# A change to a kernel

A Trainium2 kernel in raw Bass. Each change is traced through the code before it is run; then its result is given, and at the end why.

## The inputs

From the reference program:

~~~python
kernel_name = 'mk_adj_resnorm_d4_adj_r2_29c656'
~~~

The reference program's inputs, by name, type and shape:

~~~text
x: float32 [16, 512, 128]
adj: float32 [512, 512]
L0_gnn_w3_w: float32 [128, 256]
L0_gnn_w3_b: float32 [128]
L0_gnn_u3_w: float32 [128, 128]
L0_gnn_u3_b: float32 [128]
L0_gnn_w4_w: float32 [128, 256]
L0_gnn_w4_b: float32 [128]
L0_gnn_w5_w: float32 [128, 256]
L0_gnn_w5_b: float32 [128]
L0_gnn_u5_w: float32 [128, 128]
L0_gnn_u5_b: float32 [128]
L1_gnn_Theta1: float32 [640, 128]
L1_gnn_bias: float32 [128]
L2_gnn_q: float32 [128, 128]
L2_gnn_k: float32 [128, 128]
L2_gnn_v: float32 [128, 128]
L3_gnn_Ws: float32 [3, 128, 128]
L3_gnn_bias: float32 [128]
~~~

## The kernel

This version passes the check below. Parts that the changes do not touch are left out, as marked.

~~~python
from contextlib import ExitStack
import concourse.bass as bass
from concourse import mybir
F32 = mybir.dt.float32
F32R = mybir.dt.float32r
ALU = mybir.AluOpType
ACT = mybir.ActivationFunctionType
AX_X = mybir.AxisListType.X
P = 128
LANES = 4
STEPS = 5
EPS = 1e-5
STAGES = [("X0", 0)]
for step in range(STEPS):
    STAGES += [("A", 0), ("R", 0), ("U", 0), ("T", 0) if step < STEPS - 1 else ("TL", 0)]
STAGES += [("XA", 1), ("Y", 1), ("YT", 1), ("Z", 1), ("ZT", 1)]
STAGES += [("X2", 2), ("G", 2), ("S", 0), ("S", 1), ("S", 2), ("S", 3), ("O", 2), ("V", 2), ("VT", 2)]
STAGES += [("XA", 3), ("Y", 3), ("YT", 3), ("Z", 3), ("ZT3", 3)]
J = len(STAGES)
W = 3 * 0.216
NORM = [
    ("norm summed", "dve", 0.60, "summed", "bank0"),
    ("norm stats", "dve", 0.81, "stats", "summed"),
    ("norm moments", "dve", 0.37, "moments", "stats"),
    ("norm var_eps", "pool", 0.15, "var_eps", "moments"),
    ("norm neg_mean", "pool", 0.15, "neg_mean", "moments"),
    ("norm rstd", "pool", 0.96, "rstd", "var_eps"),
    ("norm shift", "pool", 0.15, "shift", "neg_mean rstd"),
    ("norm normed", "act", 1.55, "normed", "shift"),
]
NORM_SPLIT = [
    ("norm n_hi", "act", 0.52, "n_hi", "normed"),
    ("norm n_lo", "pool", 1.23, "n_lo", "n_hi"),
]
OPS = {
# ... lines 36 to 107 left out
GIVEN = {op[3]: {kind for kind in OPS for o in OPS[kind] if o[3] == op[3]}
         for ops in OPS.values() for op in ops if op[3]}
NORMS = 4
def given(signal, j):
    return sum(1 for kind, _ in STAGES[:max(j + 1, 0)] if kind in GIVEN[signal])
C_ALL = range(4)
LATE = {}
# ... lines 115 to 136 left out
LATE_FOR = {("XA hi", 1): [("adj lo", c) for c in C_ALL], ("Y t", 1): [("weights lo", 0)],
            ("XA hi", 3): [("lap lo", c) for c in C_ALL]}
LATE_FOR.update({("S masked", c): [("adjT", c)] for c in C_ALL})
DEADLINE = (0.0, 4.0, 8.0, 15.0)
START = (0.0, 4.0, 8.0, 15.0)
TURN = 240.0
HOP = {"pe": 0.28, "act": 0.20, "dve": 0.16, "pool": 0.17, "dma": 0.0}
URGENT = {}
def play(nodes, urgency, start):
    after = {key: [] for key in nodes}
    waits, at, begun = {}, {}, {}
    free = dict.fromkeys(HOP, 0.0)
    ready = {e: set() for e in HOP}
    for key, (e, _, before) in nodes.items():
        before = [b for b in before if b in nodes]
# ... lines 152 to 156 left out
    def choice(e):
        return min(((round(max(free[e], at[key]), 6), round(urgency[key], 6), e, str(key), key) for key in ready[e]),
                   default=None)
# ... lines 160 to 181 left out
    for i, ((name, engine, us, gives, needs), j) in enumerate(ops):
# ... lines 183 to 210 left out
    def parts(begun_before):
        return {(lane, 0, i) for lane in range(LANES) for i in range(n)
                if (begun[lane, b, i] - origin >= period) == begun_before}
    first = {key: nodes[key] for key in parts(False)}
    for key, (engine, us, before) in first.items():
        (name, *_), j = ops[key[2]]
        wanted = LATE_FOR.get((name, STAGES[j][1]), [])
        first[key] = (engine, us, before + wanted)
# ... lines 219 to 225 left out
    first = play(first, urgency, start)
    final = play({key: nodes[key] for key in parts(True)}, urgency, {})
    def entries(times, engine):
        order = sorted((t, key) for key, t in times.items()
                       if (LATE[key] if len(key) == 2 else nodes[key])[0] == engine)
        return [key if len(key) == 2 else (ops[key[2]][0][0], ops[key[2]][1], key[0], int(key in late_part))
                for _, key in order]
# ... lines 233 to 237 left out
    def __init__(self, j, period, begun_before):
        self.j, self.period, self.begun_before = j, period, begun_before
        self.first = isinstance(period, int) and period == begun_before
    def upto(self, signal, j):
        return self.batches(given(signal, J - 1), given(signal, j))
    def now(self, signal):
        return self.upto(signal, self.j)
    def before(self, signal):
        return self.upto(signal, self.j - 1)
    def batches(self, each, more):
        assert (self.period if isinstance(self.period, int) else 1) * each + more - self.begun_before * each >= 1
        return self.period * each + (more - self.begun_before * each)
    def row(self, k):
        return self.period * LANES + (k - self.begun_before * LANES)
def schedule(engine, groups, order, emit, emit_late=None):
    def run(entries, period):
        for entry in entries:
            if len(entry) == 2:
                emit_late(*entry)
            else:
                op, j, lane, begun_before = entry
                emit(op, *STAGES[j], lane, At(j, period, begun_before))
    first, middle, final = order
# ... lines 261 to 264 left out
def resnorm_gnn(nc, x, adj, w3_w, w3_b, u3_w, u3_b, w4_w, w4_b, w5_w, w5_b, u5_w, u5_b,
                theta, bias1, q_w, k_w, v_w, ws, bias3, out):
    B, N, D = x.shape
    assert D == P and N % P == 0 and B % LANES == 0
    C = N // P
    GROUPS = B // LANES
    order = timetable()
    SCORE = 1.0 / (8.0 * float(D) ** 0.5)
    with ExitStack() as ctx:
        def sb(name, shape, dt=F32):
            return ctx.enter_context(nc.sbuf_tensor(name, shape, dt))
        def sem(name):
            return ctx.enter_context(nc.semaphore(name))
        def lanes(name, shape, dt=F32):
            return [sb(f"{name}{k}", shape, dt) for k in range(LANES)]
        At_f = sb("At_f", [P, C, N])
        A_f = sb("A_f", [P, C, N])
# ... lines 282 to 285 left out
        adjT_hi, adjT_lo = sb("adjT_hi", [P, C, N], F32R), sb("adjT_lo", [P, C, N], F32R)
        lapT_hi, lapT_lo = sb("lapT_hi", [P, C, N], F32R), sb("lapT_lo", [P, C, N], F32R)
        W4, W34, W5, U3, U5H, QK, T0, T1, T2, VV, L0, L1, L2 = range(13)
        NW = 13
        w_hi, w_lo = sb("w_hi", [P, NW, P], F32R), sb("w_lo", [P, NW, P], F32R)
        ident = sb("ident", [P, P])
        ones = sb("ones", [P, P])
        cols = sb("cols", [P, 16])
        bias = sb("bias", [P, 4])
        BR, BZ, BV = range(3)
        neg_half = sb("neg_half", [P, C])
        eps = sb("eps", [P, C])
        zeros = sb("zeros", [P, N])
        deg = sb("deg", [P, 7, C])
        x_in = lanes("x_in", [P, C, P])
        x_nat = lanes("x_nat", [P, C, P])
        n_hi, n_lo = lanes("n_hi", [P, C, P], F32R), lanes("n_lo", [P, C, P], F32R)
        hT = lanes("hT", [P, N])
        t_hi, t_lo = lanes("t_hi", [P, N], F32R), lanes("t_lo", [P, N], F32R)
        m_hi, m_lo = lanes("m_hi", [P, N], F32R), lanes("m_lo", [P, N], F32R)
        q_hi, q_lo = lanes("q_hi", [P, N], F32R), lanes("q_lo", [P, N], F32R)
        r_buf, z_buf, v_buf = lanes("r_buf", [P, N]), lanes("z_buf", [P, N]), lanes("v_buf", [P, N])
        stats = lanes("stats", [P, C, 6])
        moments = lanes("moments", [P, C, 2])
        rstd = lanes("rstd", [P, 4, C])
        recip = lanes("recip", [P, C])
        bank0 = [ctx.enter_context(nc.psum_tensor(f"bank0_{k}", [P, N], F32)) for k in range(LANES)]
        bank1 = [ctx.enter_context(nc.psum_tensor(f"bank1_{k}", [P, N], F32)) for k in range(LANES)]
        sig = {s: [sem(f"{s}_{k}") for k in range(LANES)] for s in GIVEN}
        loaded = [sem(f"loaded_{k}") for k in range(LANES)]
        x_nat_free = [sem(f"x_nat_free_{k}") for k in range(LANES)]
        adj_loaded, w_loaded = sem("adj_loaded"), sem("w_loaded")
        bias_loaded, late_loaded = sem("bias_loaded"), sem("late_loaded")
        ident_ready, consts_ready = sem("ident_ready"), sem("consts_ready")
        w_summed, w_turned = sem("w_summed"), sem("w_turned")
        qk_copied, qk_product = sem("qk_copied"), sem("qk_product")
        w_hi_ready, w_lo_ready = sem("w_hi_ready"), sem("w_lo_ready")
        adj_turned = sem("adj_turned")
        adjT_hi_ready, adjT_lo_ready = sem("adjT_hi_ready"), sem("adjT_lo_ready")
        bias_steps = sem("bias_steps")
        adj_hi_ready, adj_lo_ready = sem("adj_hi_ready"), sem("adj_lo_ready")
        adjT_ready = sem("adjT_ready")
        late_w_steps = sem("late_w_steps")
        diag_cleared = sem("diag_cleared")
        dinv_steps, pow_ready = sem("dinv_steps"), sem("pow_ready")
        DEGREES, IS_POSITIVE, SAFE_PARTS, IS_SAFE, HAS_DINV, HAS_NEGATIVE = C, C + 1, C + 3, C + 4, C + 5, C + 6
# ... lines 332 to 338 left out
        qkT = v_buf[1]
        DEG, POSITIVE, ZERO, SAFE, POW, DINV, NEG_DINV = range(7)
        dinv_dram = nc.dram_tensor("dinv_scratch", (N,), F32, kind="Internal").ap()
        adj_rows = adj.rearrange("(c p) n -> p c n", p=P)
        x_rows = x.rearrange("b (c p) d -> b p c d", p=P)
        out_rows = out.rearrange("b (c p) d -> b p c d", p=P)
        block = ctx.enter_context(nc.Block())
        @block.sync
        def _(sp):
            for c in range(C):
                sp.dma_start(A_f[:, c, :], adj_rows[:, c, :]).then_inc(adj_loaded, 16)
            for k in range(LANES):
                sp.dma_start(x_in[k][:], x_rows[k]).then_inc(loaded[k], 16)
            sp.dma_start(late_raw[:, 0:5, :], theta.rearrange("(t f) o -> f t o", f=P)).then_inc(late_loaded, 16)
            sp.dma_start(late_raw[:, 5:8, :], ws.rearrange("k f o -> f k o")).then_inc(late_loaded, 16)
            sp.dma_start(late_raw[:, 8, :], v_w).then_inc(late_loaded, 16)
            sp.wait_ge(dinv_steps, HAS_DINV)
            sp.dma_start(dinv_dram.rearrange("(p c) -> p c", c=C), deg[:, DINV, :]).then_inc(dinv_moved, 16)
            sp.wait_ge(dinv_moved, 16)
            sp.dma_start(dinv_row[:].rearrange("q p c -> q (p c)"), dinv_dram.partition_broadcast(P)).then_inc(dinv_moved, 16)
            with sp.Fori(0, GROUPS - 1) as g:
                for k in range(LANES):
                    sp.wait_ge(sig["summed"][k], g * NORMS + 1)
                    src = x_rows[bass.ds(g * LANES + (k + LANES), 1)].rearrange("a p c d -> (a p) c d")
                    sp.dma_start(x_in[k][:], src).then_inc(loaded[k], 16)
            for k in range(LANES):
                sp.wait_ge(x_nat_free[k], 16 * GROUPS)
        @block.tensor
        def _(pe):
            def three(dst, st_hi, st_lo, mv_hi, mv_lo, start, stop, shared=False):
                pe.matmul(dst, st_hi, mv_hi, start=start, stop=False, skip_group_check=shared)
                pe.matmul(dst, st_hi, mv_lo, start=False, stop=False, skip_group_check=shared)
                return pe.matmul(dst, st_lo, mv_hi, start=False, stop=stop, skip_group_check=shared)
            pe.wait_ge(ident_ready, 1)
            pe.wait_ge(w_loaded, 16 * 7)
            for n, src in enumerate([u5_raw, q_raw, k_raw]):
                mm = pe.transpose(bank1[1][:, n * P:(n + 1) * P], src, ident[:])
            mm.then_inc(w_turned, 1)
            pe.wait_ge(w_summed, 4)
            for n, src in enumerate([w_sum[:, 0:P], w_sum[:, P:2 * P], w_sum[:, 2 * P:3 * P], u3_raw]):
                mm = pe.transpose(bank1[0][:, n * P:(n + 1) * P], src, ident[:])
            mm.then_inc(w_turned, 1)
            pe.wait_ge(qk_copied, 1)
            pe.matmul(bank1[2][:, 0:P], qkT[:, 0:P], qkT[:, P:2 * P], start=True, stop=True).then_inc(qk_product, 1)
            for c in range(C):
                for r in range(C):
                    if c == 0:
                        pe.wait_ge(adj_loaded, 16 * C)
                    mm = pe.transpose(bank0[c][:, r * P:(r + 1) * P], A_f[:, r, c * P:(c + 1) * P], ident[:])
                mm.then_inc(adj_turned, 1)
            pe.wait_ge(w_hi_ready, 3)
            pe.wait_ge(w_lo_ready, 3)
            pe.wait_ge(adjT_hi_ready, C)
            pe.wait_ge(adjT_lo_ready, C)
            def emit(op, kind, layer, k, at):
                def need(signal):
                    pe.wait_ge(sig[signal][k], at.before(signal))
                b0, b1 = bank0[k][:], bank1[k][:]
                def transposes(src):
                    for c in range(C):
                        mm = pe.transpose(bank0[k][:, c * P:(c + 1) * P], src(c), ident[:])
                    mm.then_inc(sig["bank0"][k], 1)
                def rows_hi(dst, mv_hi, mv_lo, start):
                    need("n_hi")
                    for c in range(C):
                        pe.matmul(dst, n_hi[k][:, c, :], mv_hi[:, c, :], start=start and c == 0, stop=False)
                        pe.matmul(dst, n_hi[k][:, c, :], mv_lo[:, c, :], start=False, stop=False)
                def rows_lo(dst, mv_hi):
                    need("n_lo")
                    for c in range(C):
                        mm = pe.matmul(dst, n_lo[k][:, c, :], mv_hi[:, c, :], start=False, stop=(c == C - 1))
                    mm.then_inc(sig["bank1"][k], 1)
                def weight(dst, w, mv_hi, mv_lo, start, stop, shared=False):
                    return three(dst, w_hi[:, w, :], w_lo[:, w, :], mv_hi[k][:], mv_lo[k][:], start, stop, shared)
                mix_hi, mix_lo = (adj_hi, adj_lo) if layer == 1 else (lapT_hi, lapT_lo)
                if op == "X0 turn":
                    if not at.first:
                        need("summed")
                    pe.wait_ge(loaded[k], at.batches(16, 16))
                    transposes(lambda c: x_in[k][:, c, :])
                if op == "A hi":
                    rows_hi(b1, adjT_hi, adjT_lo, True)
                if op == "A lo":
                    rows_lo(b1, adjT_hi)
                if op == "R u3":
                    need("t_hi")
                    need("t_lo")
                    weight(b0, U3, t_hi, t_lo, True, False)
                if op == "R w4":
                    need("m_hi")
                    need("m_lo")
                    weight(b0, W4, m_hi, m_lo, False, True).then_inc(sig["bank0"][k], 1)
                if op == "R w5":
                    weight(b1, W5, m_hi, m_lo, True, False)
                if op == "U w34":
                    need("r_tanh")
                    weight(b0, W34, m_hi, m_lo, False, True, shared=True).then_inc(sig["bank0"][k], 1)
                if op == "U u5":
                    need("q_hi")
                    need("q_lo")
                    weight(b1, U5H, q_hi, q_lo, False, True).then_inc(sig["bank1"][k], 1)
                if op == "T turn":
                    need("h_new")
# ... lines 442 to 451 left out
                        pe.wait_ge(lapT_lo_ready, C)
                    rows_hi(b1, mix_hi, mix_lo, True)
                if op == "XA lo":
                    rows_lo(b1, mix_hi)
                if op == "Y t":
                    if at.first:
                        pe.wait_ge(w_hi_ready, 4)
                        pe.wait_ge(w_lo_ready, 4)
                    need("t_hi")
                    need("t_lo")
                    weight(b0, T1 if layer == 1 else L1, t_hi, t_lo, True, False)
                if op == "Y m":
                    need("m_hi")
                    need("m_lo")
                    weight(b0, T2 if layer == 1 else L2, m_hi, m_lo, False, True).then_inc(sig["bank0"][k], 1)
                if op in ("Y turn", "Z turn", "V turn"):
                    need("hT_copied")
# ... lines 469 to 477 left out
                if op == "G qk":
                    need("t_hi")
                    need("t_lo")
                    weight(b1, QK, t_hi, t_lo, True, True).then_inc(sig["bank1"][k], 1)
                if op == "S scores":
                    if layer == 0:
# ... lines 484 to 488 left out
                if op == "S sum hi":
                    pe.wait_ge(sig["m_hi"][k], at.now("m_hi"))
                    if layer == 0:
                        need("n_hi")
# ... lines 493 to 495 left out
                if op == "S sum lo":
                    pe.wait_ge(sig["m_lo"][k], at.now("m_lo"))
                    pe.matmul(b1, n_hi[k][:, layer, :], m_lo[k][:], start=False, stop=(layer == C - 1))\
                        .then_inc(sig["bank1"][k], 1)
                if op == "O sums":
                    need("e_sum")
                    for r in range(C):
                        mm = pe.matmul(bank0[k][:, 2 * r:2 * r + 2], v_buf[k][:, r * P:(r + 1) * P],
                                       ones[:, 0:2], start=True, stop=True)
                    mm.then_inc(sig["bank0"][k], 1)
                if op == "V v":
                    need("m_hi")
                    need("m_lo")
                    weight(b1, VV, m_hi, m_lo, True, True).then_inc(sig["bank1"][k], 1)
            schedule(pe, GROUPS, order["pe"], emit)
        @block.scalar
        def _(act):
            for dst, src in [(w4_raw, w4_w), (w3_raw, w3_w), (w5_raw, w5_w), (u3_raw, u3_w), (u5_raw, u5_w),
                             (q_raw, q_w), (k_raw, k_w)]:
                act.dma_start(dst, src).then_inc(w_loaded, 16)
            for n, b in enumerate([w3_b, w4_b, w5_b, u3_b, u5_b, bias1, bias3]):
                act.dma_start(cols[:, n:n + 1], b.rearrange("(p a) -> p a", a=1)).then_inc(bias_loaded, 16)
            act.wait_ge(w_turned, 1)
            act.activation(qkT[:, 0:2 * P], bank1[1][:, P:3 * P], ACT.Copy).then_inc(qk_copied, 1)
            act.activation(w_hi[:, U5H, :], bank1[1][:, 0:P], ACT.Copy, scale=0.25).then_inc(w_hi_ready, 1)
            act.wait_ge(w_turned, 2)
            act.activation(w_hi[:, W4:U3 + 1, :], bank1[0][:].rearrange("p (w o) -> p w o", o=P), ACT.Copy, scale=0.5)\
                .then_inc(w_hi_ready, 1)
            act.wait_ge(qk_product, 1)
            act.activation(w_hi[:, QK, :], bank1[2][:, 0:P], ACT.Copy).then_inc(w_hi_ready, 1)
            for c in range(C):
                act.wait_ge(adj_turned, c + 1)
                act.activation(adjT_hi[:, c, :], bank0[c][:], ACT.Copy).then_inc(adjT_hi_ready, 1)
            act.wait_ge(bias_steps, 5)
            def late(what, c):
                if what == "adj hi":
                    act.activation(adj_hi[:, c, :], A_f[:, c, :], ACT.Copy).then_inc(adj_hi_ready, 1)
                if what == "weights hi":
                    act.wait_ge(late_w_steps, 8)
                    act.activation(w_hi[:, T0:L2 + 1, :], late_w[:], ACT.Copy).then_inc(w_hi_ready, 1)
                if what == "lap hi":
                    act.wait_ge(lap_ready, c + 1)
                    act.wait_ge(dinv_steps, HAS_NEGATIVE)
                    act.activation(lapT_hi[:, c, :], A_f[:, c, :], ACT.Copy, scale=deg[:, NEG_DINV, c:c + 1])\
                        .then_inc(lapT_hi_ready, 1)
            def emit(op, kind, layer, k, at):
                def wait(signal):
                    act.wait_ge(sig[signal][k], at.now(signal))
                def copy(signal, dst, src):
                    act.activation(dst, src, ACT.Copy).then_inc(sig[signal][k], 1)
                b0, b1 = bank0[k][:], bank1[k][:]
                if op == "X0 n_hi":
                    act.wait_ge(loaded[k], at.batches(16, 16))
                    act.activation(n_hi[k][:], x_in[k][:], ACT.Copy, scale=2.0).then_inc(sig["n_hi"][k], 1)
                if op == "X0 t_hi":
                    wait("bank0")
                    act.activation(t_hi[k][:], b0, ACT.Copy, scale=2.0).then_inc(sig["t_hi"][k], 1)
                if op == "X0 hT":
                    wait("bank0")
                    act.activation(hT[k][:], b0, ACT.Copy, scale=2.0).then_inc(sig["hT_copied"][k], 1)
                if op == "A m_hi":
                    wait("bank1")
                    copy("m_hi", m_hi[k][:], b1)
                if op == "R r_tanh":
                    wait("bank0")
                    act.activation(r_buf[k][:], b0, ACT.Tanh, bias=bias[:, BR:BR + 1], scale=0.5)\
                        .then_inc(sig["r_tanh"][k], 1)
                if op == "R q_hi":
                    wait("rh")
                    copy("q_hi", q_hi[k][:], r_buf[k][:])
                if op == "U z_tanh":
# ... lines 567 to 569 left out
                if op == "U v_tanh":
                    wait("bank1")
                    act.activation(v_buf[k][:], b1, ACT.Tanh, bias=bias[:, BV:BV + 1]).then_inc(sig["v_tanh"][k], 1)
                if op == "T n_hi":
                    wait("bank0")
                    copy("n_hi", n_hi[k][:], b0)
                if op == "T t_hi":
                    wait("h_new")
                    copy("t_hi", t_hi[k][:], hT[k][:])
                if op == "norm normed":
                    wait("shift")
                    for c in range(C):
                        mm = act.activation(x_nat[k][:, c, :], x_nat[k][:, c, :], ACT.Identity,
                                            bias=rstd[k][:, 3, c:c + 1], scale=rstd[k][:, 2, c:c + 1])
                    mm.then_inc(sig["normed"][k], 1)
                if op == "norm n_hi":
                    wait("normed")
                    copy("n_hi", n_hi[k][:], x_nat[k][:])
                if op == "ZT store":
                    wait("normed")
                    dst = out_rows[bass.ds(at.row(k), 1)].rearrange("a p c d -> (a p) c d")
                    act.dma_start(dst, x_nat[k][:]).then_inc(x_nat_free[k], 16)
                if op == "X t_hi":
                    wait("bank0")
# ... lines 594 to 614 left out
                if op == "S r_tanh":
                    if layer > 0:
                        act.wait_ge(sig["e_sum"][k], at.before("e_sum"))
                    wait("bank0")
                    act.activation(r_buf[k][:], b0, ACT.Tanh, scale=SCORE).then_inc(sig["r_tanh"][k], 1)
                if op == "S s_exp":
                    wait("r_tanh")
                    act.activation(r_buf[k][:], r_buf[k][:], ACT.Exp, scale=8.0).then_inc(sig["s_exp"][k], 1)
                if op == "O m_hi":
                    wait("bank1")
# ... lines 625 to 630 left out
        def _(dve):
            dve.memset(ones[:], 1.0).then_inc(consts_ready, 1)
            dve.memset(eps[:], EPS).then_inc(consts_ready, 1)
            dve.memset(neg_half[:], -0.5).then_inc(consts_ready, 1)
            dve.memset(zeros[:], 0.0).then_inc(consts_ready, 1)
            dve.wait_ge(w_loaded, 16 * 7)
            dve.tensor_tensor(w_sum[:, 0:P], w4_raw[:, 0:P], w4_raw[:, P:2 * P], ALU.add).then_inc(w_summed, 1)
            dve.tensor_tensor(w_sum[:, 3 * P:4 * P], w3_raw[:, 0:P], w3_raw[:, P:2 * P], ALU.add)\
                .then_inc(w_summed, 1)
            dve.tensor_tensor(w_sum[:, 2 * P:3 * P], w5_raw[:, 0:P], w5_raw[:, P:2 * P], ALU.add)\
                .then_inc(w_summed, 1)
            dve.wait_ge(w_summed, 3)
            dve.tensor_tensor(w_sum[:, P:2 * P], w_sum[:, 3 * P:4 * P], w_sum[:, 0:P], ALU.subtract)\
                .then_inc(w_summed, 1)
            dve.wait_ge(bias_loaded, 16 * 7)
            dve.tensor_tensor(cols[:, 9:10], cols[:, 1:2], cols[:, 3:4], ALU.add).then_inc(bias_steps, 1)
            dve.tensor_tensor(cols[:, 10:11], cols[:, 0:1], cols[:, 3:4], ALU.add).then_inc(bias_steps, 1)
            dve.tensor_tensor(bias[:, BV:BV + 1], cols[:, 2:3], cols[:, 4:5], ALU.add).then_inc(bias_steps, 1)
            dve.wait_ge(bias_steps, 2)
            dve.tensor_scalar(bias[:, BR:BR + 1], cols[:, 9:10], 0.5, None, ALU.mult).then_inc(bias_steps, 1)
            dve.tensor_scalar(bias[:, BZ:BZ + 1], cols[:, 10:11], 0.5, None, ALU.mult).then_inc(bias_steps, 1)
            dve.wait_ge(w_hi_ready, 2)
            dve.scalar_tensor_tensor(w_lo[:, U5H, :], bank1[1][:, 0:P], 0.25, w_hi[:, U5H, :].bitcast(F32),
                                     ALU.mult, ALU.subtract).then_inc(w_lo_ready, 1)
            dve.scalar_tensor_tensor(w_lo[:, W4:U3 + 1, :], bank1[0][:].rearrange("p (w o) -> p w o", o=P), 0.5,
                                     w_hi[:, W4:U3 + 1, :].bitcast(F32), ALU.mult, ALU.subtract)\
                .then_inc(w_lo_ready, 1)
            dve.wait_ge(w_hi_ready, 3)
            dve.tensor_tensor(w_lo[:, QK, :], bank1[2][:, 0:P], w_hi[:, QK, :].bitcast(F32), ALU.subtract)\
                .then_inc(w_lo_ready, 1)
            for c in range(C):
                dve.wait_ge(adjT_hi_ready, c + 1)
                dve.tensor_tensor(adjT_lo[:, c, :], bank0[c][:], adjT_hi[:, c, :].bitcast(F32), ALU.subtract)\
                    .then_inc(adjT_lo_ready, 1)
            def late(what, c):
                if what == "weights lo":
                    dve.wait_ge(w_hi_ready, 4)
                    dve.tensor_tensor(w_lo[:, T0:L2 + 1, :], late_w[:], w_hi[:, T0:L2 + 1, :].bitcast(F32),
                                      ALU.subtract).then_inc(w_lo_ready, 1)
                if what == "degree":
                    dve.wait_ge(diag_cleared, c + 1)
                    dve.tensor_reduce(deg[:, DEG, c:c + 1], A_f[:, c, :], AX_X, ALU.add).then_inc(dinv_steps, 1)
                if what == "positive":
                    dve.wait_ge(dinv_steps, DEGREES)
                    dve.tensor_scalar(deg[:, POSITIVE, :], deg[:, DEG, :], 0.0, None, ALU.is_gt)\
                        .then_inc(dinv_steps, 1)
                if what == "safe a":
                    dve.wait_ge(dinv_steps, IS_POSITIVE)
                    dve.tensor_scalar(deg[:, ZERO, :], deg[:, POSITIVE, :], -1.0, 1.0, ALU.mult, ALU.add)\
                        .then_inc(dinv_steps, 1)
                    dve.scalar_tensor_tensor(deg[:, SAFE, :], deg[:, DEG, :], 0.0, deg[:, POSITIVE, :],
                                             ALU.max, ALU.mult).then_inc(dinv_steps, 1)
                if what == "safe b":
                    dve.wait_ge(dinv_steps, SAFE_PARTS)
                    dve.tensor_tensor(deg[:, SAFE, :], deg[:, SAFE, :], deg[:, ZERO, :], ALU.add)\
                        .then_inc(dinv_steps, 1)
                if what == "dinv":
                    dve.wait_ge(pow_ready, 1)
                    dve.tensor_tensor(deg[:, DINV, :], deg[:, POW, :], deg[:, POSITIVE, :], ALU.mult)\
                        .then_inc(dinv_steps, 1)
                if what == "negative":
                    dve.wait_ge(dinv_steps, HAS_DINV)
                    dve.tensor_scalar(deg[:, NEG_DINV, :], deg[:, DINV, :], -1.0, None, ALU.mult)\
                        .then_inc(dinv_steps, 1)
                if what == "lap lo":
                    dve.wait_ge(lapT_hi_ready, c + 1)
                    dve.scalar_tensor_tensor(lapT_lo[:, c, :], A_f[:, c, :], deg[:, NEG_DINV, c:c + 1],
                                             lapT_hi[:, c, :].bitcast(F32), ALU.mult, ALU.subtract)\
                        .then_inc(lapT_lo_ready, 1)
            def emit(op, kind, layer, k, at):
                def wait(signal):
                    dve.wait_ge(sig[signal][k], at.now(signal))
                def low(signal, dst, src, hi):
                    dve.tensor_tensor(dst, src, hi.bitcast(F32), ALU.subtract).then_inc(sig[signal][k], 1)
# ... lines 705 to 739 left out
                if op == "norm summed":
                    if kind == "TL" and not at.first:
                        dve.wait_ge(x_nat_free[k], at.batches(16, 0))
                    wait("bank0")
                    if kind == "VT":
# ... lines 745 to 751 left out
                    else:
                        mm = dve.tensor_tensor(x_nat[k][:], b0.rearrange("p (c d) -> p c d", c=C), x_nat[k][:], ALU.add)
                    mm.then_inc(sig["summed"][k], 1)
                if op == "norm stats":
                    wait("summed")
                    for c in range(C):
                        mm = dve.bn_stats(stats[k][:, c, :], x_nat[k][:, c, :])
                    mm.then_inc(sig["stats"][k], 1)
                if op == "norm moments":
                    wait("stats")
                    dve.tensor_copy(recip[k][:, 0:1], stats[k][:, 0, 1:2])
                    for c in range(C):
                        mm = dve.bn_aggr(moments[k][:, c, :], stats[k][:, c, :])
                    mm.then_inc(sig["moments"][k], 1)
                if op == "X t_lo":
                    wait("t_hi")
                    low("t_lo", t_lo[k][:], b0, t_hi[k][:])
                if op == "XA m_lo":
                    wait("m_hi")
                    low("m_lo", m_lo[k][:], b1, m_hi[k][:])
                if op == "YT n_lo":
# ... lines 773 to 794 left out
        @block.gpsimd
        def _(pool):
            pool.wait_ge(consts_ready, 1)
            pool.affine_select(out=ident[:], in_=ones[:], compare_op=ALU.is_equal, fill=0.0, base=0,
                               pattern=[[-1, P]], channel_multiplier=1).then_inc(ident_ready, 1)
            pool.wait_ge(consts_ready, 4)
            pool.wait_ge(adjT_lo_ready, C)
            def late(what, c):
                def w(i):
                    return late_w[:, i - T0, :]
                def theta_raw(i):
                    return late_raw[:, i, :]
                def ws_raw(i):
                    return late_raw[:, 5 + i, :]
                def zero(n):
                    return zeros[:, 0:n]
                if what == "adj lo":
                    pool.wait_ge(adj_hi_ready, c + 1)
                    pool.tensor_tensor(adj_lo[:, c, :], A_f[:, c, :], adj_hi[:, c, :].bitcast(F32), ALU.subtract)\
                        .then_inc(adj_lo_ready, 1)
                if what == "weights a":
                    pool.wait_ge(late_loaded, 16 * 3)
                    pool.tensor_tensor(w(T2), theta_raw(2), theta_raw(4), ALU.add).then_inc(late_w_steps, 1)
                    pool.tensor_tensor(w(T1), theta_raw(1), theta_raw(3), ALU.add).then_inc(late_w_steps, 1)
                    pool.tensor_tensor(w(L0), ws_raw(0), ws_raw(2), ALU.subtract).then_inc(late_w_steps, 1)
                    pool.tensor_tensor(w(L2), ws_raw(2), ws_raw(2), ALU.add).then_inc(late_w_steps, 1)
                if what == "weights b":
                    pool.tensor_tensor(w(L1), ws_raw(1), zero(P), ALU.add).then_inc(late_w_steps, 1)
                    pool.tensor_tensor(w(VV), late_raw[:, 8, :], zero(P), ALU.add).then_inc(late_w_steps, 1)
                    pool.wait_ge(late_w_steps, 1)
                    pool.tensor_tensor(w(T0), theta_raw(0), w(T2), ALU.subtract).then_inc(late_w_steps, 1)
                    pool.wait_ge(late_w_steps, 7)
                    pool.tensor_tensor(w(T2), w(T2), w(T2), ALU.add).then_inc(late_w_steps, 1)
                if what == "diagonal":
                    pool.wait_ge(adj_lo_ready, c + 1)
                    pool.affine_select(out=A_f[:, c, :], in_=A_f[:, c, :], compare_op=ALU.not_equal, fill=0.0,
                                       base=c * P, pattern=[[-1, N]], channel_multiplier=1).then_inc(diag_cleared, 1)
                if what == "pow":
                    pool.wait_ge(dinv_steps, IS_SAFE)
                    pool.tensor_tensor(deg[:, POW, :], deg[:, SAFE, :], neg_half[:], ALU.pow).then_inc(pow_ready, 1)
                if what == "adjT":
                    pool.tensor_tensor(At_f[:, c, :], adjT_hi[:, c, :].bitcast(F32), adjT_lo[:, c, :].bitcast(F32),
                                       ALU.add).then_inc(adjT_ready, 1)
                if what == "lap rows":
                    pool.wait_ge(adjT_ready, c + 1)
                    pool.wait_ge(dinv_moved, 32)
                    pool.tensor_tensor(A_f[:, c, :].rearrange("q (c p) -> q c p", p=P),
                                       At_f[:, c, :].rearrange("q (c p) -> q c p", p=P),
                                       dinv_row[:].rearrange("q p c -> q c p"), ALU.mult).then_inc(lap_rows_ready, 1)
                if what == "lap diagonal":
                    pool.wait_ge(lap_rows_ready, c + 1)
                    pool.affine_select(out=A_f[:, c, :], in_=A_f[:, c, :], compare_op=ALU.not_equal, fill=0.0,
                                       base=c * P, pattern=[[-1, N]], channel_multiplier=1).then_inc(lap_ready, 1)
            def emit(op, kind, layer, k, at):
                def wait(signal):
                    pool.wait_ge(sig[signal][k], at.now(signal))
                def low(signal, dst, src, hi):
                    pool.tensor_tensor(dst, src, hi.bitcast(F32), ALU.subtract).then_inc(sig[signal][k], 1)
                if op == "T t_lo":
                    wait("t_hi")
                    low("t_lo", t_lo[k][:], hT[k][:], t_hi[k][:])
                if op == "norm var_eps":
                    wait("moments")
                    pool.tensor_tensor(rstd[k][:, 0, :], moments[k][:, :, 1], eps[:], ALU.add)\
                        .then_inc(sig["var_eps"][k], 1)
                if op == "norm neg_mean":
                    wait("moments")
                    pool.tensor_tensor(rstd[k][:, 1, :], zeros[:, 0:C], moments[k][:, :, 0], ALU.subtract)\
                        .then_inc(sig["neg_mean"][k], 1)
                if op == "norm rstd":
                    wait("var_eps")
                    pool.tensor_tensor(rstd[k][:, 2, :], rstd[k][:, 0, :], neg_half[:], ALU.pow)\
                        .then_inc(sig["rstd"][k], 1)
                if op == "norm shift":
                    wait("neg_mean")
                    wait("rstd")
                    pool.tensor_tensor(rstd[k][:, 3, :], rstd[k][:, 1, :], rstd[k][:, 2, :], ALU.mult)\
                        .then_inc(sig["shift"][k], 1)
                if op == "norm n_lo":
                    wait("n_hi")
                    low("n_lo", n_lo[k][:], x_nat[k][:], n_hi[k][:])
                if op == "S e_sum":
                    wait("masked")
                    if layer == 0:
                        pool.tensor_tensor(v_buf[k][:], r_buf[k][:], zeros[:], ALU.add)\
                            .then_inc(sig["e_sum"][k], 1)
                    else:
                        pool.wait_ge(sig["e_sum"][k], at.before("e_sum"))
                        pool.tensor_tensor(v_buf[k][:], v_buf[k][:], r_buf[k][:], ALU.add)\
                            .then_inc(sig["e_sum"][k], 1)
            schedule(pool, GROUPS, order["pool"], emit, late)
_INS = ['x', 'adj', 'L0_gnn_w3_w', 'L0_gnn_w3_b', 'L0_gnn_u3_w', 'L0_gnn_u3_b', 'L0_gnn_w4_w', 'L0_gnn_w4_b',
        'L0_gnn_w5_w', 'L0_gnn_w5_b', 'L0_gnn_u5_w', 'L0_gnn_u5_b', 'L1_gnn_Theta1', 'L1_gnn_bias',
        'L2_gnn_q', 'L2_gnn_k', 'L2_gnn_v', 'L3_gnn_Ws', 'L3_gnn_bias']
def kernel(**inputs):
# ... lines 890 to 895 left out
    for name in _INS:
        a = _np.ascontiguousarray(inputs[name])
        arrays[f"in_{name}"] = a
        args.append(nc.dram_tensor(f"in_{name}", a.shape, _mybir.dt.from_np(a.dtype), kind="ExternalInput").ap())
    shape = _np.asarray(inputs['x']).shape
    args.append(nc.dram_tensor("out_0", shape, _mybir.dt.float32, kind="ExternalOutput").ap())
# ... lines 902 to 905 left out
~~~

## The check

Each version is built for the chip and then run in the instruction-level simulator with its race detector on. The run must end, and the outputs must be finite and agree with the reference within bounds. A version can fail by a data race, a semaphore race, a deadlock, NaN or inf, wrong values, a read of memory that it has not written, or a refusal by the build. The simulator fills memory that was never written with NaN and refuses most reads of bytes that still belong to an earlier tile.

## Change 1, to the kernel above

~~~diff
--- before.py
+++ after.py
@@ -23,10 +23,8 @@
     ("norm stats", "dve", 0.81, "stats", "summed"),
     ("norm moments", "dve", 0.37, "moments", "stats"),
     ("norm var_eps", "pool", 0.15, "var_eps", "moments"),
-    ("norm neg_mean", "pool", 0.15, "neg_mean", "moments"),
     ("norm rstd", "pool", 0.96, "rstd", "var_eps"),
-    ("norm shift", "pool", 0.15, "shift", "neg_mean rstd"),
-    ("norm normed", "act", 1.55, "normed", "shift"),
+    ("norm normed", "dve", 0.60, "normed", "rstd"),
 ]
 NORM_SPLIT = [
     ("norm n_hi", "act", 0.52, "n_hi", "normed"),
@@ -307,19 +305,20 @@
         r_buf, z_buf, v_buf = lanes("r_buf", [P, N]), lanes("z_buf", [P, N]), lanes("v_buf", [P, N])
         stats = lanes("stats", [P, C, 6])
         moments = lanes("moments", [P, C, 2])
-        rstd = lanes("rstd", [P, 4, C])
+        rstd = lanes("rstd", [P, 2, C])
         recip = lanes("recip", [P, C])
         bank0 = [ctx.enter_context(nc.psum_tensor(f"bank0_{k}", [P, N], F32)) for k in range(LANES)]
         bank1 = [ctx.enter_context(nc.psum_tensor(f"bank1_{k}", [P, N], F32)) for k in range(LANES)]
         sig = {s: [sem(f"{s}_{k}") for k in range(LANES)] for s in GIVEN}
         loaded = [sem(f"loaded_{k}") for k in range(LANES)]
         x_nat_free = [sem(f"x_nat_free_{k}") for k in range(LANES)]
-        adj_loaded, w_loaded = sem("adj_loaded"), sem("w_loaded")
+        adj_loaded = [sem(f"adj_loaded_{c}") for c in range(C)]
+        w_loaded = sem("w_loaded")
         bias_loaded, late_loaded = sem("bias_loaded"), sem("late_loaded")
         ident_ready, consts_ready = sem("ident_ready"), sem("consts_ready")
         w_summed, w_turned = sem("w_summed"), sem("w_turned")
-        qk_copied, qk_product = sem("qk_copied"), sem("qk_product")
-        w_hi_ready, w_lo_ready = sem("w_hi_ready"), sem("w_lo_ready")
+        w_hi_ready = sem("w_hi_ready")
+        w_lo_ready = sem("w_lo_ready")
         adj_turned = sem("adj_turned")
         adjT_hi_ready, adjT_lo_ready = sem("adjT_hi_ready"), sem("adjT_lo_ready")
         bias_steps = sem("bias_steps")
@@ -346,8 +345,11 @@
         @block.sync
         def _(sp):
             for c in range(C):
-                sp.dma_start(A_f[:, c, :], adj_rows[:, c, :]).then_inc(adj_loaded, 16)
-            for k in range(LANES):
+                sp.dma_start(A_f[:, c, :], adj_rows[:, c, :]).then_inc(adj_loaded[c], 16)
+            sp.dma_start(x_in[0][:], x_rows[0]).then_inc(loaded[0], 16)
+            for n, b in enumerate([w3_b, w4_b, w5_b, u3_b, u5_b, bias1, bias3]):
+                sp.dma_start(cols[:, n:n + 1], b.rearrange("(p a) -> p a", a=1)).then_inc(bias_loaded, 16)
+            for k in range(1, LANES):
                 sp.dma_start(x_in[k][:], x_rows[k]).then_inc(loaded[k], 16)
             sp.dma_start(late_raw[:, 0:5, :], theta.rearrange("(t f) o -> f t o", f=P)).then_inc(late_loaded, 16)
             sp.dma_start(late_raw[:, 5:8, :], ws.rearrange("k f o -> f k o")).then_inc(late_loaded, 16)
@@ -370,26 +372,22 @@
                 pe.matmul(dst, st_hi, mv_lo, start=False, stop=False, skip_group_check=shared)
                 return pe.matmul(dst, st_lo, mv_hi, start=False, stop=stop, skip_group_check=shared)
             pe.wait_ge(ident_ready, 1)
+            for r in range(C):
+                pe.wait_ge(adj_loaded[r], 16)
+                for c in range(C):
+                    mm = pe.transpose(bank0[c][:, r * P:(r + 1) * P], A_f[:, r, c * P:(c + 1) * P], ident[:])
+                    if r == C - 1:
+                        mm.then_inc(adj_turned, 1)
             pe.wait_ge(w_loaded, 16 * 7)
             for n, src in enumerate([u5_raw, q_raw, k_raw]):
-                mm = pe.transpose(bank1[1][:, n * P:(n + 1) * P], src, ident[:])
+                mm = pe.transpose(bank1[2][:, n * P:(n + 1) * P], src, ident[:])
             mm.then_inc(w_turned, 1)
             pe.wait_ge(w_summed, 4)
             for n, src in enumerate([w_sum[:, 0:P], w_sum[:, P:2 * P], w_sum[:, 2 * P:3 * P], u3_raw]):
-                mm = pe.transpose(bank1[0][:, n * P:(n + 1) * P], src, ident[:])
+                mm = pe.transpose(bank1[3][:, n * P:(n + 1) * P], src, ident[:])
             mm.then_inc(w_turned, 1)
-            pe.wait_ge(qk_copied, 1)
-            pe.matmul(bank1[2][:, 0:P], qkT[:, 0:P], qkT[:, P:2 * P], start=True, stop=True).then_inc(qk_product, 1)
-            for c in range(C):
-                for r in range(C):
-                    if c == 0:
-                        pe.wait_ge(adj_loaded, 16 * C)
-                    mm = pe.transpose(bank0[c][:, r * P:(r + 1) * P], A_f[:, r, c * P:(c + 1) * P], ident[:])
-                mm.then_inc(adj_turned, 1)
-            pe.wait_ge(w_hi_ready, 3)
-            pe.wait_ge(w_lo_ready, 3)
-            pe.wait_ge(adjT_hi_ready, C)
-            pe.wait_ge(adjT_lo_ready, C)
+            pe.wait_ge(w_hi_ready, 2)
+            pe.matmul(bank1[1][:, 0:P], qkT[:, 0:P], qkT[:, P:2 * P], start=True, stop=True).then_inc(w_turned, 1)
             def emit(op, kind, layer, k, at):
                 def need(signal):
                     pe.wait_ge(sig[signal][k], at.before(signal))
@@ -412,15 +410,27 @@
                     return three(dst, w_hi[:, w, :], w_lo[:, w, :], mv_hi[k][:], mv_lo[k][:], start, stop, shared)
                 mix_hi, mix_lo = (adj_hi, adj_lo) if layer == 1 else (lapT_hi, lapT_lo)
                 if op == "X0 turn":
+                    if at.first:
+                        pe.wait_ge(adjT_hi_ready, k + 1)
+                        pe.wait_ge(adjT_lo_ready, k + 1)
                     if not at.first:
                         need("summed")
                     pe.wait_ge(loaded[k], at.batches(16, 16))
                     transposes(lambda c: x_in[k][:, c, :])
                 if op == "A hi":
+                    if at.first and at.j == 1:
+                        pe.wait_ge(adjT_hi_ready, C)
+                        pe.wait_ge(adjT_lo_ready, C)
+                        if k == 1:
+                            pe.wait_ge(w_hi_ready, 4)
+                            pe.wait_ge(w_lo_ready, 3)
                     rows_hi(b1, adjT_hi, adjT_lo, True)
                 if op == "A lo":
                     rows_lo(b1, adjT_hi)
                 if op == "R u3":
+                    if at.first and at.j == 2 and k == 0:
+                        pe.wait_ge(w_hi_ready, 3)
+                        pe.wait_ge(w_lo_ready, 2)
                     need("t_hi")
                     need("t_lo")
                     weight(b0, U3, t_hi, t_lo, True, False)
@@ -455,7 +465,7 @@
                     rows_lo(b1, mix_hi)
                 if op == "Y t":
                     if at.first:
-                        pe.wait_ge(w_hi_ready, 4)
+                        pe.wait_ge(w_hi_ready, 5)
                         pe.wait_ge(w_lo_ready, 4)
                     need("t_hi")
                     need("t_lo")
@@ -513,22 +523,20 @@
             for dst, src in [(w4_raw, w4_w), (w3_raw, w3_w), (w5_raw, w5_w), (u3_raw, u3_w), (u5_raw, u5_w),
                              (q_raw, q_w), (k_raw, k_w)]:
                 act.dma_start(dst, src).then_inc(w_loaded, 16)
-            for n, b in enumerate([w3_b, w4_b, w5_b, u3_b, u5_b, bias1, bias3]):
-                act.dma_start(cols[:, n:n + 1], b.rearrange("(p a) -> p a", a=1)).then_inc(bias_loaded, 16)
-            act.wait_ge(w_turned, 1)
-            act.activation(qkT[:, 0:2 * P], bank1[1][:, P:3 * P], ACT.Copy).then_inc(qk_copied, 1)
-            act.activation(w_hi[:, U5H, :], bank1[1][:, 0:P], ACT.Copy, scale=0.25).then_inc(w_hi_ready, 1)
-            act.wait_ge(w_turned, 2)
-            act.activation(w_hi[:, W4:U3 + 1, :], bank1[0][:].rearrange("p (w o) -> p w o", o=P), ACT.Copy, scale=0.5)\
-                .then_inc(w_hi_ready, 1)
-            act.wait_ge(qk_product, 1)
-            act.activation(w_hi[:, QK, :], bank1[2][:, 0:P], ACT.Copy).then_inc(w_hi_ready, 1)
             for c in range(C):
                 act.wait_ge(adj_turned, c + 1)
                 act.activation(adjT_hi[:, c, :], bank0[c][:], ACT.Copy).then_inc(adjT_hi_ready, 1)
-            act.wait_ge(bias_steps, 5)
+            act.wait_ge(w_turned, 1)
+            act.activation(w_hi[:, U5H, :], bank1[2][:, 0:P], ACT.Copy, scale=0.25).then_inc(w_hi_ready, 1)
+            act.activation(qkT[:, 0:2 * P], bank1[2][:, P:3 * P], ACT.Copy).then_inc(w_hi_ready, 1)
+            act.wait_ge(w_turned, 2)
+            act.activation(w_hi[:, W4:U3 + 1, :], bank1[3][:].rearrange("p (w o) -> p w o", o=P), ACT.Copy, scale=0.5)\
+                .then_inc(w_hi_ready, 1)
+            act.wait_ge(w_turned, 3)
+            act.activation(w_hi[:, QK, :], bank1[1][:, 0:P], ACT.Copy).then_inc(w_hi_ready, 1)
             def late(what, c):
                 if what == "adj hi":
+                    act.wait_ge(adj_loaded[c], 16)
                     act.activation(adj_hi[:, c, :], A_f[:, c, :], ACT.Copy).then_inc(adj_hi_ready, 1)
                 if what == "weights hi":
                     act.wait_ge(late_w_steps, 8)
@@ -557,6 +565,8 @@
                     wait("bank1")
                     copy("m_hi", m_hi[k][:], b1)
                 if op == "R r_tanh":
+                    if at.first and at.j == 2:
+                        act.wait_ge(bias_steps, 5)
                     wait("bank0")
                     act.activation(r_buf[k][:], b0, ACT.Tanh, bias=bias[:, BR:BR + 1], scale=0.5)\
                         .then_inc(sig["r_tanh"][k], 1)
@@ -576,12 +586,6 @@
                 if op == "T t_hi":
                     wait("h_new")
                     copy("t_hi", t_hi[k][:], hT[k][:])
-                if op == "norm normed":
-                    wait("shift")
-                    for c in range(C):
-                        mm = act.activation(x_nat[k][:, c, :], x_nat[k][:, c, :], ACT.Identity,
-                                            bias=rstd[k][:, 3, c:c + 1], scale=rstd[k][:, 2, c:c + 1])
-                    mm.then_inc(sig["normed"][k], 1)
                 if op == "norm n_hi":
                     wait("normed")
                     copy("n_hi", n_hi[k][:], x_nat[k][:])
@@ -642,6 +646,19 @@
             dve.wait_ge(w_summed, 3)
             dve.tensor_tensor(w_sum[:, P:2 * P], w_sum[:, 3 * P:4 * P], w_sum[:, 0:P], ALU.subtract)\
                 .then_inc(w_summed, 1)
+            for c in range(C):
+                dve.wait_ge(adjT_hi_ready, c + 1)
+                dve.tensor_tensor(adjT_lo[:, c, :], bank0[c][:], adjT_hi[:, c, :].bitcast(F32), ALU.subtract)\
+                    .then_inc(adjT_lo_ready, 1)
+            dve.wait_ge(w_hi_ready, 3)
+            dve.scalar_tensor_tensor(w_lo[:, U5H, :], bank1[2][:, 0:P], 0.25, w_hi[:, U5H, :].bitcast(F32),
+                                     ALU.mult, ALU.subtract).then_inc(w_lo_ready, 1)
+            dve.scalar_tensor_tensor(w_lo[:, W4:U3 + 1, :], bank1[3][:].rearrange("p (w o) -> p w o", o=P), 0.5,
+                                     w_hi[:, W4:U3 + 1, :].bitcast(F32), ALU.mult, ALU.subtract)\
+                .then_inc(w_lo_ready, 1)
+            dve.wait_ge(w_hi_ready, 4)
+            dve.tensor_tensor(w_lo[:, QK, :], bank1[1][:, 0:P], w_hi[:, QK, :].bitcast(F32), ALU.subtract)\
+                .then_inc(w_lo_ready, 1)
             dve.wait_ge(bias_loaded, 16 * 7)
             dve.tensor_tensor(cols[:, 9:10], cols[:, 1:2], cols[:, 3:4], ALU.add).then_inc(bias_steps, 1)
             dve.tensor_tensor(cols[:, 10:11], cols[:, 0:1], cols[:, 3:4], ALU.add).then_inc(bias_steps, 1)
@@ -649,22 +666,9 @@
             dve.wait_ge(bias_steps, 2)
             dve.tensor_scalar(bias[:, BR:BR + 1], cols[:, 9:10], 0.5, None, ALU.mult).then_inc(bias_steps, 1)
             dve.tensor_scalar(bias[:, BZ:BZ + 1], cols[:, 10:11], 0.5, None, ALU.mult).then_inc(bias_steps, 1)
-            dve.wait_ge(w_hi_ready, 2)
-            dve.scalar_tensor_tensor(w_lo[:, U5H, :], bank1[1][:, 0:P], 0.25, w_hi[:, U5H, :].bitcast(F32),
-                                     ALU.mult, ALU.subtract).then_inc(w_lo_ready, 1)
-            dve.scalar_tensor_tensor(w_lo[:, W4:U3 + 1, :], bank1[0][:].rearrange("p (w o) -> p w o", o=P), 0.5,
-                                     w_hi[:, W4:U3 + 1, :].bitcast(F32), ALU.mult, ALU.subtract)\
-                .then_inc(w_lo_ready, 1)
-            dve.wait_ge(w_hi_ready, 3)
-            dve.tensor_tensor(w_lo[:, QK, :], bank1[2][:, 0:P], w_hi[:, QK, :].bitcast(F32), ALU.subtract)\
-                .then_inc(w_lo_ready, 1)
-            for c in range(C):
-                dve.wait_ge(adjT_hi_ready, c + 1)
-                dve.tensor_tensor(adjT_lo[:, c, :], bank0[c][:], adjT_hi[:, c, :].bitcast(F32), ALU.subtract)\
-                    .then_inc(adjT_lo_ready, 1)
             def late(what, c):
                 if what == "weights lo":
-                    dve.wait_ge(w_hi_ready, 4)
+                    dve.wait_ge(w_hi_ready, 5)
                     dve.tensor_tensor(w_lo[:, T0:L2 + 1, :], late_w[:], w_hi[:, T0:L2 + 1, :].bitcast(F32),
                                       ALU.subtract).then_inc(w_lo_ready, 1)
                 if what == "degree":
@@ -763,6 +767,12 @@
                     for c in range(C):
                         mm = dve.bn_aggr(moments[k][:, c, :], stats[k][:, c, :])
                     mm.then_inc(sig["moments"][k], 1)
+                if op == "norm normed":
+                    wait("rstd")
+                    for c in range(C):
+                        mm = dve.tensor_scalar(x_nat[k][:, c, :], x_nat[k][:, c, :], moments[k][:, c, 0:1],
+                                               rstd[k][:, 1, c:c + 1], ALU.subtract, ALU.mult)
+                    mm.then_inc(sig["normed"][k], 1)
                 if op == "X t_lo":
                     wait("t_hi")
                     low("t_lo", t_lo[k][:], b0, t_hi[k][:])
@@ -798,7 +808,6 @@
             pool.affine_select(out=ident[:], in_=ones[:], compare_op=ALU.is_equal, fill=0.0, base=0,
                                pattern=[[-1, P]], channel_multiplier=1).then_inc(ident_ready, 1)
             pool.wait_ge(consts_ready, 4)
-            pool.wait_ge(adjT_lo_ready, C)
             def late(what, c):
                 def w(i):
                     return late_w[:, i - T0, :]
@@ -833,6 +842,7 @@
                     pool.wait_ge(dinv_steps, IS_SAFE)
                     pool.tensor_tensor(deg[:, POW, :], deg[:, SAFE, :], neg_half[:], ALU.pow).then_inc(pow_ready, 1)
                 if what == "adjT":
+                    pool.wait_ge(adjT_lo_ready, c + 1)
                     pool.tensor_tensor(At_f[:, c, :], adjT_hi[:, c, :].bitcast(F32), adjT_lo[:, c, :].bitcast(F32),
                                        ALU.add).then_inc(adjT_ready, 1)
                 if what == "lap rows":
@@ -857,19 +867,10 @@
                     wait("moments")
                     pool.tensor_tensor(rstd[k][:, 0, :], moments[k][:, :, 1], eps[:], ALU.add)\
                         .then_inc(sig["var_eps"][k], 1)
-                if op == "norm neg_mean":
-                    wait("moments")
-                    pool.tensor_tensor(rstd[k][:, 1, :], zeros[:, 0:C], moments[k][:, :, 0], ALU.subtract)\
-                        .then_inc(sig["neg_mean"][k], 1)
                 if op == "norm rstd":
                     wait("var_eps")
-                    pool.tensor_tensor(rstd[k][:, 2, :], rstd[k][:, 0, :], neg_half[:], ALU.pow)\
+                    pool.tensor_tensor(rstd[k][:, 1, :], rstd[k][:, 0, :], neg_half[:], ALU.pow)\
                         .then_inc(sig["rstd"][k], 1)
-                if op == "norm shift":
-                    wait("neg_mean")
-                    wait("rstd")
-                    pool.tensor_tensor(rstd[k][:, 3, :], rstd[k][:, 1, :], rstd[k][:, 2, :], ALU.mult)\
-                        .then_inc(sig["shift"][k], 1)
                 if op == "norm n_lo":
                     wait("n_hi")
                     low("n_lo", n_lo[k][:], x_nat[k][:], n_hi[k][:])
~~~

### Trace

1. The diff, hunk by hunk.
- NORM drops neg_mean and shift; "norm normed" moves to dve and needs rstd.
- `rstd` shrinks to [P,2,C]; `adj_loaded` becomes one semaphore per c; `qk_copied` and `qk_product` go.
- sp: adj loads use `adj_loaded[c]`; the bias DMAs move here from act.
- pe prologue: adj transposes first; raw weights to bank1[2], summed weights to bank1[3], the QK product to bank1[1]; the four closing waits go.
- pe emit: first-period waits in X0 turn, A hi, R u3; Y t waits for `w_hi_ready` 5.
- act: adjT_hi copies first; four `w_hi_ready` increments; the `bias_steps` wait moves into R r_tanh.
- dve: adjT_lo and w_lo move before the bias sums; new `tensor_scalar` for normed.
- pool: the `adjT_lo_ready` wait moves into "adjT"; rstd goes to slot 1.

2. Counts. Act increments `w_hi_ready`: U5H 1, qkT 2, W4..U3 3, QK 4, late weights 5. Dve increments `w_lo_ready`: U5H 1, W4..U3 2, QK 3, late 4. `w_turned`: 1 and 2 from the transposes, 3 from the product. Y t (5, 4) and "weights lo" (5) match these. Each `adj_loaded[c]` has one DMA and is waited at 16.

3. Can the prologue deadlock? Pe: adj transposes, `w_loaded` 112, `w_summed` 4 (dve, before anything that needs pe), `w_hi_ready` 2. Act: `adj_turned` 1..4, `w_turned` 1, then increments 1 and 2, so the product runs. Dve waits for `w_hi_ready` 3 and 4, which need `w_turned` 2 and 3, both already reachable. There is no cycle.

4. bank0[k]. Trip r=0 writes columns 0..127 of all four banks; trip r=3 writes 384..511 and increments `adj_turned` once per c. The Trainium skill, "TensorE: Matmul & The Clock Gate", states that matmuls finish in program order, so count c+1 covers bank0[c]. Act reads it, then dve after `adjT_hi_ready` c+1. X0 turn on lane k overwrites bank0[k] after `adjT_lo_ready` k+1, which is dve's read of that bank. Ordered.

5. bank1 in the prologue. bank1[2]: act reads columns 0..127 and 128..383; dve reads 0..127 after `w_hi_ready` 3, past both act reads. bank1[3]: act read (3), dve read after 3. bank1[1]: pe writes, act reads after `w_turned` 3, dve after `w_hi_ready` 4. No two engines overlap in a bank here.

6. First overwrite of bank1[k] in the schedule: "A hi" at j=1, `rows_hi(b1, adjT_hi, adjT_lo, True)`.
- k=0: bank1[0] is no longer used in the prologue.
- k=1: waits `w_hi_ready` 4 and `w_lo_ready` 3, which cover both reads of bank1[1].
- k=2 and k=3: no w wait in their own branch. Is there another path to dve's reads (`w_lo_ready` 1 for bank1[2], 2 for bank1[3])? `adjT_lo_ready` C is incremented before those dve reads. `need("n_hi")` comes from act's X0 n_hi, which follows act's prologue; the prologue and this op wait only for `adj_turned`, `w_turned` and `loaded[k]`, not for dve's w_lo. One path is pe program order behind lane 1's A hi (`w_lo_ready` 3) or lane 0's R u3 (`w_lo_ready` 2).

7. Does lane 1's A hi precede those of lanes 2 and 3 on pe? The order comes from `play` and `timetable`, partly left out. The printed `START = (0.0, 4.0, 8.0, 15.0)` and `DEADLINE` rise with the lane, and all lanes run the same `ops` list. Lane 1 starts 4 before lane 2 with the earlier deadline, and only the X0 ops stand before A hi. The printed lines point to lanes 0, 1, 2, 3 for this op, so the wait at k=1 covers lanes 2 and 3.

8. Weights for R. `R u3` waits (3, 2) only for k=0, which covers W4..U3 and U5H, hi and lo. Other lanes: lane 1 has waited (4, 3) at its A hi; lanes 2 and 3 follow it by step 7. On lane 0, "R w5" and "R w4" are in the same stage; the op order inside R is in the left-out OPS. "R w5" overwrites b1, so it has to follow the A m readers. m_lo is not in the printed pool ops and the dve lines of A m_lo are left out. QK for "G qk" comes after Y t's (5, 4). No printed line leaves these open.

9. `at.first and at.j == 2` in R r_tanh. STAGES[1] is A and STAGES[2] is R, so the indices agree. Bias BR, BZ, BV are all within `bias_steps` 5; z_tanh and v_tanh of a lane follow its r_tanh on act. `first` needs `period == begun_before` with an integer period: entries of the first batch either sit in period 0 with flag 0, or, if late, far beyond j=2. `cols[:, 5:7]` (bias1, bias3): dve waits `bias_loaded` 112; act learns of it through `bias_steps` 5. Covered.

10. `qkT = v_buf[1]`. Act writes it, pe reads it in the product, act's v_tanh of lane 1 rewrites it later, after act's wait on `w_turned` 3. The aliases of `w_sum` and the raw weights are in lines 332 to 338, left out. Act's scheduled ops all follow `w_turned` 3, which covers every pe read of them; dve's ops follow `w_hi_ready` 4, which carries the same.

11. Pool lost `wait_ge(adjT_lo_ready, C)`. What did it guard? "adjT" now waits c+1, and that count implies `adjT_hi_ready` c+1 through dve. "adj lo" reads A_f[c] after `adj_hi_ready` c+1, and act waited `adj_loaded[c]`. "diagonal" writes A_f[c], which pe's transposes read: `adj_lo_ready` follows `adj_hi_ready`, which act issues after waiting `adj_turned` 4. "weights a/b" write `late_w` after `late_loaded` 48; whether `late_w` aliases a prologue buffer is left out. The sp DMAs into `late_raw` carry no wait either way. "weights b" follows "weights a" by the LATE table, also left out.

12. The new normed op. `tensor_scalar(x_nat, x_nat, moments[k][:, c, 0:1], rstd[k][:, 1, c:c+1], subtract, mult)` gives (x − mean)·rstd, equal to x·rstd + (−mean·rstd). Both pointer scalars are F32; the Trainium skill, "VectorE: DVE Perf Modes", requires two such scalars to share a dtype. `wait("rstd")` implies var_eps, moments, stats and summed, so dve's own earlier writes of `moments` and `x_nat` are complete. In place, with identical patterns.

13. Reuse across norms. The next `bn_aggr` rewrites `moments` after stats and summed of the next norm, which depend on n_hi, which waits normed. Pool's next write of rstd slot 1 follows the next var_eps and moments, hence normed. Across batches, "ZT store" waits normed and TL's summed waits `x_nat_free`. The increment rides on the last of the C instructions of an in-order queue. `GIVEN` is built from OPS, so neg_mean and shift semaphores vanish with their ops.

14. Forecast. No certain fault appears in the printed lines. The riskiest new access is A hi on lanes 2 and 3 overwriting bank1[2] and bank1[3] while dve reads them; it is closed by `pe.wait_ge(w_lo_ready, 3)` at k=1, given the lane order of step 7. A smaller risk is the changed timetable exposing an unguarded pair in left-out code, which would be a data race. The version is expected to pass.

Verdict before the run: it passes the check (chance of passing: 62 in 100).

### Result

The version passed the check.

## Why change 1 passed

A near version failed with a data race:

~~~text
PsumBankConflict: PSUM bank conflict (core 0): DVE READ(bank1_2) and the earlier Activation READ(bank1_2) both use PSUM bank 6, partitions 0-31, and nothing orders them: the earlier instruction is Activation instruction #14 and engine DVE is only synchronized with Activation instructions through #13.
Prior Instruction I-3431 : ACT Activation out=[dt.float32@v_buf1_set:[[512, 128], [1, 256]]] in=[dt.float32@bank1_2_set+128:[[512, 128], [1, 256]], 0, 1, 0] func=ActivationFunctionType.Copy  update:S[w_hi_ready]++1
[cut]
~~~

From that version to this one:

~~~diff
--- before.py
+++ after.py
@@ -387,5 +387,5 @@
                 mm = pe.transpose(bank1[3][:, n * P:(n + 1) * P], src, ident[:])
             mm.then_inc(w_turned, 1)
-            pe.wait_ge(w_hi_ready, 3)
+            pe.wait_ge(w_hi_ready, 2)
             pe.matmul(bank1[1][:, 0:P], qkT[:, 0:P], qkT[:, P:2 * P], start=True, stop=True).then_inc(w_turned, 1)
             def emit(op, kind, layer, k, at):
@@ -430,5 +430,5 @@
                 if op == "R u3":
                     if at.first and at.j == 2 and k == 0:
-                        pe.wait_ge(w_hi_ready, 2)
+                        pe.wait_ge(w_hi_ready, 3)
                         pe.wait_ge(w_lo_ready, 2)
                     need("t_hi")
@@ -529,8 +529,8 @@
             act.wait_ge(w_turned, 1)
             act.activation(w_hi[:, U5H, :], bank1[2][:, 0:P], ACT.Copy, scale=0.25).then_inc(w_hi_ready, 1)
+            act.activation(qkT[:, 0:2 * P], bank1[2][:, P:3 * P], ACT.Copy).then_inc(w_hi_ready, 1)
             act.wait_ge(w_turned, 2)
             act.activation(w_hi[:, W4:U3 + 1, :], bank1[3][:].rearrange("p (w o) -> p w o", o=P), ACT.Copy, scale=0.5)\
                 .then_inc(w_hi_ready, 1)
-            act.activation(qkT[:, 0:2 * P], bank1[2][:, P:3 * P], ACT.Copy).then_inc(w_hi_ready, 1)
             act.wait_ge(w_turned, 3)
             act.activation(w_hi[:, QK, :], bank1[1][:, 0:P], ACT.Copy).then_inc(w_hi_ready, 1)
@@ -651,5 +651,5 @@
                 dve.tensor_tensor(adjT_lo[:, c, :], bank0[c][:], adjT_hi[:, c, :].bitcast(F32), ALU.subtract)\
                     .then_inc(adjT_lo_ready, 1)
-            dve.wait_ge(w_hi_ready, 2)
+            dve.wait_ge(w_hi_ready, 3)
             dve.scalar_tensor_tensor(w_lo[:, U5H, :], bank1[2][:, 0:P], 0.25, w_hi[:, U5H, :].bitcast(F32),
                                      ALU.mult, ALU.subtract).then_inc(w_lo_ready, 1)
~~~

The weakest place is `bank1[2]` in the prologue. Act reads it twice: columns 0..127 for `w_hi[:, U5H, :]` and columns 128..383 for `qkT`. Dve reads columns 0..127 for `w_lo[:, U5H, :]`. The Trainium skill, "PSUM — Partial Sum Buffer", states that two engines on one bank and quadrant collide, reads against reads and disjoint columns included. The message applies the same rule.

In this version the `qkT` copy gives increment 2 of `w_hi_ready`, the W4..U3 copy from `bank1[3]` gives 3, and `dve.wait_ge(w_hi_ready, 3)` puts both dve reads after all three act reads.

In the near version the `qkT` copy came after the W4..U3 copy and gave increment 3, while dve waited `w_hi_ready` 2. The message names that pair: the Activation Copy from `bank1_2_set+128` into `v_buf1_set` is instruction #14, and DVE is synchronized only through #13. The two reads share no column, yet nothing ordered them within the bank.

In the original kernel the `qkT` copy stood before the U5H copy on act, so `dve.wait_ge(w_hi_ready, 2)` already covered it.

The overwrite of `bank1[2]` and `bank1[3]` by "A hi" on lanes 2 and 3 has no wait on `w_lo_ready` in its own branch, only on `adjT_hi_ready`, `adjT_lo_ready` and `n_hi`. It likely rests on lane 1's `pe.wait_ge(w_lo_ready, 3)` standing earlier on pe.

The trace in hindsight. Step 5 decided it: "dve reads 0..127 after `w_hi_ready` 3, past both act reads", which is the pair that failed in the near version. Step 14 ranked the "A hi" overwrite on lanes 2 and 3 as riskier than this bank. Steps 7 and 8 inferred the lane order on pe from `START` and `DEADLINE`, with `play` and `timetable` partly left out. Steps 10 and 11 left the buffer aliases and the LATE table unseen. The run with the race detector settles these doubts for the simulator: no unordered pair was reported under the emitted order. A chip run: not run.

To carry over. When prologue reads of PSUM are reordered and merged onto one counting semaphore, renumber the increments and check that each other engine's wait covers every read of that bank, disjoint columns included, not only the read that produces its operand.
